# A change to a kernel

A Trainium2 kernel in raw Bass. Each change is traced through the code before it is run; then its result is given, and at the end why.

## The inputs

From the reference program:

~~~python
kernel_name = 'mk_decoder_preln_d4_seqx_r8_7ec63b'
~~~

The reference program's inputs, by name, type and shape:

~~~text
x: float32 [1, 1024, 128]
ctx_1024: float32 [1, 6404, 128]
mask_BxS2_bf1: bool [1, 6404]
mask_Bx1x1xS2_ik0: int32 [1, 1, 1, 6404]
L0_attn_W_Q: float32 [128, 128]
L0_attn_W_K: float32 [128, 128]
L0_attn_W_V: float32 [128, 128]
L0_attn_W_O: float32 [128, 128]
L0_xattn_Wq: float32 [128, 1024]
L0_xattn_bq: float32 [1024]
L0_xattn_Wk: float32 [128, 1024]
L0_xattn_bk: float32 [1024]
L0_xattn_Wv: float32 [128, 1024]
L0_xattn_bv: float32 [1024]
L0_xattn_Wo: float32 [1024, 128]
L0_xattn_bo: float32 [128]
L0_ffn_w1_w: float32 [512, 128]
L0_ffn_w1_s: float32 [512]
L0_ffn_w2_w: float32 [512, 128]
L0_ffn_w2_s: float32 [512]
L0_ffn_h1_w: float32 [512, 512]
L0_ffn_h1_s: float32 [512]
L0_ffn_h2_w: float32 [512, 512]
L0_ffn_h2_s: float32 [512]
L0_ffn_w3_w: float32 [128, 512]
L0_ffn_w3_s: float32 [128]
L1_attn_Wq: float32 [128, 1024]
L1_attn_bq: float32 [1024]
L1_attn_Wk: float32 [128, 1024]
L1_attn_bk: float32 [1024]
L1_attn_Wv: float32 [128, 1024]
L1_attn_bv: float32 [1024]
L1_attn_Wo: float32 [1024, 128]
L1_attn_bo: float32 [128]
L1_xattn_Wq: float32 [128, 128]
L1_xattn_Wkv: float32 [128, 256]
L1_ffn_W1: float32 [512, 128]
L1_ffn_b1: float32 [512]
L1_ffn_W2: float32 [128, 512]
L1_ffn_b2: float32 [128]
L2_attn_W_in: float32 [192, 128]
L2_attn_W_gate: float32 [192, 128]
L2_attn_conv_w: float32 [192, 1, 4]
L2_attn_conv_b: float32 [192]
L2_attn_W_out: float32 [128, 192]
L2_attn_rg_in_w: float32 [192, 192]
L2_attn_rg_in_b: float32 [192]
L2_attn_rg_gate_w: float32 [192, 192]
L2_attn_rg_gate_b: float32 [192]
L2_attn_forget_lambda: float32 [192]
L2_attn_mlp_gate_w: float32 [192, 128]
L2_attn_mlp_up_w: float32 [192, 128]
L2_attn_mlp_down_w: float32 [128, 192]
L2_attn_norm1_w: float32 [128]
L2_attn_norm2_w: float32 [128]
L2_xattn_Wq: float32 [128, 128]
L2_xattn_Wk: float32 [128, 128]
L2_xattn_Wv: float32 [128, 128]
L2_xattn_Wo: float32 [128, 128]
L2_ffn_sim_matrix: float32 [128, 16]
L2_ffn_gates: float32 [16]
L2_ffn_q_proj: float32 [16, 128, 128]
L2_ffn_k_proj: float32 [16, 128, 128]
L2_ffn_v_proj: float32 [16, 128, 128]
L2_ffn_o_proj: float32 [16, 128, 128]
L3_attn_W_Q: float32 [8, 16, 16]
L3_attn_W_K: float32 [8, 16, 16]
L3_attn_W_V: float32 [8, 16, 16]
L3_attn_W_G: float32 [128, 128]
L3_attn_W_O: float32 [128, 128]
L3_attn_gn_weight: float32 [128]
L3_attn_gn_bias: float32 [128]
L3_xattn_Wq: float32 [128, 128]
L3_xattn_bq: float32 [128]
L3_xattn_Wk: float32 [128, 128]
L3_xattn_bk: float32 [128]
L3_xattn_Wv: float32 [128, 128]
L3_xattn_bv: float32 [128]
L3_xattn_Wo: float32 [128, 128]
L3_xattn_bo: float32 [128]
L3_ffn_gate: float32 [128, 8]
L3_ffn_experts_w1: float32 [8, 128, 512]
L3_ffn_experts_w2: float32 [8, 512, 128]
L3_ffn_experts_w3: float32 [8, 128, 512]
~~~

## The kernel

This version passes the check below. Parts that the changes do not touch are left out, as marked.

~~~python
from contextlib import ExitStack
import math
import numpy as np
import concourse.bass as bass
from concourse import mybir
F32 = mybir.dt.float32
BF16 = mybir.dt.bfloat16
I32 = mybir.dt.int32
U32 = mybir.dt.uint32
ALU = mybir.AluOpType
ACT = mybir.ActivationFunctionType
AX = mybir.AxisListType.X
D = 128
S = 1024
HALF = 512
TOK_TILES = S // 128
CHUNK = 512
# ... lines 18 to 22 left out
class Signal:
    def __init__(self, sem):
        self.sem, self.n, self.base = sem, 0, 0
    def up(self):
        self.n += 1
        return self.sem, 1
# ... lines 29 to 31 left out
    def at(self, k):
        assert k > 0
        return self.sem, self.base + k
# ... lines 35 to 37 left out
    def all(self):
        return self.sem, self.n
class Kernel:
    def __init__(self, nc, ctx):
        self.nc, self.ctx, self.semaphores, self.idle, self.tiles = nc, ctx, {}, [], 0
        self.ps = ctx.enter_context(nc.psum_tensor("ps", [128, 8, HALF], F32))
    def named(self, name):
        if name not in self.semaphores:
            self.semaphores[name] = self.idle.pop(0) if self.idle else Signal(self.ctx.enter_context(self.nc.semaphore(f"{name}_{self.tiles}")))
# ... lines 47 to 55 left out
    def tile(self, stack, name, shape, dt=F32):
        self.tiles += 1
        return stack.enter_context(self.nc.sbuf_tensor(f"{name}_{self.tiles}", list(shape), dt))
    def load(self, stack, arrived, name, src, shape=None, dt=F32):
# ... lines 60 to 62 left out
    def barrier(self, *landed):
        for sig in landed:
            self.nc.sync.wait_ge(*sig.all())
        self.nc.all_engine_barrier()
def layer_norm(k, src, dst, tmp, center=True, weight=None, after=None):
    nc, ps, C = k.nc, k.ps, k.consts
# ... lines 69 to 71 left out
    def pe():
        if center:
            for h, sl in enumerate(HALVES):
                if after:
                    nc.tensor.wait_ge(*after[h])
                nc.tensor.matmul(ps[:, h, :], lhsT=C.mean[:], rhs=src[:, sl], start=True, stop=True).then_inc(*mean_done.up())
        for h, sl in enumerate(HALVES):
            nc.tensor.wait_ge(*squared.at(h + 1))
            nc.tensor.matmul(ps[:, 2 + h, :], lhsT=C.mean[:], rhs=tmp[:, sl], start=True, stop=True).then_inc(*var_done.up())
    def act():
# ... lines 82 to 87 left out
        for h, sl in enumerate(HALVES):
            nc.scalar.wait_ge(*var_done.at(h + 1))
            nc.scalar.activation(tmp[:, sl], ps[:, 2 + h, :], ACT.Sqrt, bias=C.eps[:, 0:1]).then_inc(*rooted.up())
# ... lines 91 to 107 left out
def ffn_ternary_gated(k, io, X, stack):
    nc, ps = k.nc, k.ps
    F = io["L0_ffn_w1_w"].shape[1]
    T = F // 128
    arrived, gate_mm, gated, up_mm, upped, one_mm, first, two_mm, second, down_mm, x_added = k(
# ... lines 113 to 121 left out
    for e in (nc.tensor, nc.scalar, nc.vector):
        e.wait_ge(*arrived.all())
    def pe():
# ... lines 125 to 142 left out
        for half, sl in enumerate(HALVES):
            nc.tensor.wait_ge(*first.at((half + 1) * T))
# ... lines 145 to 153 left out
    def act():
        for half, sl in enumerate(HALVES):
            for m in range(T):
                nc.scalar.wait_ge(*gate_mm.at(half * T + m + 1))
                nc.scalar.activation(a[:, m, sl], ps[:, 4 + m, :], ACT.Silu, scale=s1[:, m:m + 1]).then_inc(*gated.up())
        for half, sl in enumerate(HALVES):
            for m in range(T):
                nc.scalar.wait_ge(*one_mm.at(half * T + m + 1))
                nc.scalar.activation(b[:, m, sl], ps[:, 4 - 4 * half + m, :], ACT.Gelu, scale=t1[:, m:m + 1]).then_inc(*first.up())
        for half, sl in enumerate(HALVES):
            for m in range(T):
                nc.scalar.wait_ge(*two_mm.at(half * T + m + 1))
                nc.scalar.activation(a[:, m, sl], ps[:, 4 - 4 * half + m, :], ACT.Gelu, scale=t2[:, m:m + 1]).then_inc(*second.up())
# ... lines 167 to 178 left out
def ternary(k, arrived, w, work, s, bank, name):
    nc, ps = k.nc, k.ps
    summed, mean_of, ternarized = k(name + "_summed", name + "_mean", name + "_step")
    n = w.shape[-1]
    def pe():
        nc.tensor.wait_ge(*summed.at(1))
        nc.tensor.matmul(ps[:, bank, 0:1], lhsT=k.consts.mean[:], rhs=s[:, 0:1], start=True, stop=True).then_inc(*mean_of.up())
# ... lines 186 to 204 left out
def ffn_ternary_gelu(k, io, X, stack):
    nc, ps = k.nc, k.ps
# ... lines 207 to 217 left out
    nc.scalar.wait_ge(*arrived.all())
    first = ternary(k, arrived.all(), w1[:], work[:, 0, :], s[:, 0, :], 4, "w1")
    second = ternary(k, arrived.all(), w2[:].rearrange("p k n -> p (k n)"), work[:, 1, :], s[:, 1, :], 5, "w2")
    def pe():
        nc.tensor.wait_ge(*first)
# ... lines 223 to 232 left out
    def act():
        for half, sl in enumerate(HALVES):
            for m in range(T):
                nc.scalar.wait_ge(*hid_mm.at(half * T + m + 1))
                nc.scalar.activation(a[:, m, sl], ps[:, 4 - 4 * half + m, :], ACT.Gelu, bias=b1[:, m:m + 1]).then_inc(*hidden.up())
# ... lines 238 to 244 left out
def recurrent_block(k, io, X, stack):
    nc, ps = k.nc, k.ps
# ... lines 247 to 264 left out
    for e in (nc.tensor, nc.scalar, nc.vector):
        e.wait_ge(*arrived.all())
    def decay_act():
        nc.scalar.activation(c[:, 0, :], lam[:], ACT.Abs).then_inc(*softplus.up())
        nc.scalar.wait_ge(*softplus.at(1))
        nc.scalar.activation(c[:, 0, :], c[:, 0, :], ACT.Exp, scale=-1.0).then_inc(*softplus.up())
        nc.scalar.wait_ge(*softplus.at(2))
        nc.scalar.activation(c[:, 0, :], c[:, 0, :], ACT.Ln, bias=1.0).then_inc(*softplus.up())
# ... lines 273 to 303 left out
    def gates_act():
# ... lines 305 to 312 left out
        for half, sl in enumerate(HALVES):
            for m in range(T):
                nc.scalar.wait_ge(*rg_mm.at(2 * half + m + 1))
                nc.scalar.activation(rg[:, m, sl], ps[0:R, 4 + 2 * half + m, :], ACT.Sigmoid, bias=gate_b[:, m:m + 1]).then_inc(*rg_done.up())
        for half, sl in enumerate(HALVES):
            for m in range(T):
                nc.scalar.wait_ge(*ig_mm.at(2 * half + m + 1))
                nc.scalar.activation(ig[:, m, sl], ps[0:R, 2 * half + m, :], ACT.Sigmoid, bias=in_b[:, m:m + 1]).then_inc(*ig_done.up())
        nc.scalar.wait_ge(*decay_set.at(2))
        nc.scalar.wait_ge(*rg_done.at(4))
        for m in range(T):
            nc.scalar.activation(rg[:, m, :], rg[:, m, :], ACT.Exp, scale=c[:, 1, m:m + 1]).then_inc(*decayed.up())
# ... lines 325 to 327 left out
        for m in range(T):
            nc.scalar.wait_ge(*beta_step.at(m + 1))
            nc.scalar.activation(t1[:, m, :], t1[:, m, :], ACT.Sqrt, scale=-1.0, bias=k.consts.one_eps[0:R, 0:1]).then_inc(*beta_set.up())
# ... lines 331 to 400 left out
    nc, ps = k.nc, k.ps
# ... lines 402 to 423 left out
def spread_rows(k, rows, sel, n, dst, after):
    nc, ps = k.nc, k.ps
    spread_mm, spread = k("spread_mm", "spread")
    def pe():
        for mark in after:
            nc.tensor.wait_ge(*mark)
        for m in range(n):
            for h, sl in enumerate(HALVES):
# ... lines 432 to 434 left out
                nc.tensor.matmul(ps[:, 4 + i % 4, :], lhsT=sel[:, m, :], rhs=rows[:, sl], start=True, stop=True).then_inc(*spread_mm.up())
# ... lines 436 to 444 left out
def ffn_experts(k, io, X, stack):
    nc, ps = k.nc, k.ps
# ... lines 447 to 458 left out
    top, both = k.tile(stack, "top", [128, TOK_TILES, 8]), k.tile(stack, "both", [128, TOK_TILES, 2])
# ... lines 460 to 475 left out
    def route_pe():
        nc.tensor.wait_ge(*gate_in.all())
# ... lines 478 to 573 left out
    nc, ps = k.nc, k.ps
# ... lines 575 to 596 left out
def cosformer(k, io, X, stack):
    nc, ps = k.nc, k.ps
# ... lines 599 to 623 left out
    def constants():
# ... lines 625 to 628 left out
        p.memset(zero_row[:], 0.0).then_inc(*made.up())
        p.wait_ge(*made.at(1))
# ... lines 631 to 637 left out
        copied.then_inc(*made.up())
        for half, sl in enumerate(HALVES):
            nc.tensor.wait_ge(*made.at(2))
# ... lines 641 to 647 left out
    def pe():
# ... lines 649 to 716 left out
        nc.tensor.wait_ge(*arrived.all())
# ... lines 718 to 746 left out
    def act():
# ... lines 748 to 752 left out
        def relate(p, x, dst, bias, b, sig):
# ... lines 754 to 756 left out
            nc.scalar.activation(dst[:, p % 2, :], ps[:, b:b + 2, :].rearrange("p a n -> p (a n)"), ACT.Relu, bias=bias[:, p:p + 1]).then_inc(*sig.up())
        nc.scalar.wait_ge(*arrived.all())
# ... lines 759 to 780 left out
    def dve():
# ... lines 782 to 795 left out
        def scale(p):
# ... lines 797 to 807 left out
        nc.vector.wait_ge(*arrived.all())
# ... lines 809 to 840 left out
def retention(k, io, X, stack):
    nc, ps = k.nc, k.ps
# ... lines 843 to 857 left out
    rows, mine = k.tile(stack, "set_rows", [128, 4, 2]), k.tile(stack, "mine", [128, 2])
    group, mask = k.tile(stack, "group", [128, 8, 16]), k.tile(stack, "mask", [128, HALF])
    zero_row = k.tile(stack, "zero_row", [1, HALF], BF16)
    def constants():
# ... lines 862 to 866 left out
        p.memset(zero_row[:], 0.0).then_inc(*made.up())
        p.wait_ge(*made.at(1))
        p.affine_select(out=rows[:], in_=rows[:], compare_op=ALU.is_ge, fill=0.0, base=0, pattern=[[-32, 4], [-16, 2]], channel_multiplier=1)
        p.affine_select(out=group[:], in_=group[:], compare_op=ALU.is_ge, fill=0.0, base=0, pattern=[[-16, 8], [0, 16]], channel_multiplier=1)
        p.affine_select(out=mask[:, 0:128], in_=mask[:, 0:128], compare_op=ALU.is_ge, fill=0.0, base=0, pattern=[[1, 128]], channel_multiplier=-1).then_inc(*made.up())
        p.wait_ge(*made.at(2))
        p.affine_select(out=rows[:], in_=rows[:], compare_op=ALU.is_ge, fill=0.0, base=15, pattern=[[32, 4], [16, 2]], channel_multiplier=-1)
        p.affine_select(out=group[:], in_=group[:], compare_op=ALU.is_ge, fill=0.0, base=15, pattern=[[16, 8], [0, 16]], channel_multiplier=-1).then_inc(*made.up())
        v.wait_ge(*made.at(3))
        v.tensor_reduce(mine[:], rows[:].rearrange("p a g -> p g a"), AX, ALU.add).then_inc(*sets_ready.up())
    constants()
    normed = layer_norm(k, X, h, tmp)
    def project_pe():
        nc.tensor.wait_ge(*arrived.all())
        nc.tensor.wait_ge(*made.at(3))
# ... lines 882 to 892 left out
    def project_dve():
        nc.vector.wait_ge(*arrived.all())
# ... lines 895 to 908 left out
    def project_act():
        nc.scalar.wait_ge(*made.at(3))
# ... lines 911 to 979 left out
    def act():
# ... lines 981 to 986 left out
        def root(half):
            nc.scalar.wait_ge(*squares_mm.at(half + 1))
            nc.scalar.activation(sq[:, HALVES[half]], ps[:, 6, :], ACT.Sqrt, bias=k.consts.eps[:, 0:1]).then_inc(*rooted.up())
# ... lines 990 to 1004 left out
    def dve():
# ... lines 1006 to 1019 left out
        for n in range(len(units)):
            if diagonal(n):
# ... lines 1022 to 1024 left out
                nc.vector.tensor_tensor(Pr[:, n % 8, :, 0:width(n)], ps[:, 2 * (n % 3):2 * (n % 3) + 2, 0:width(n)],
                                        mask[:, 0:width(n)].unsqueeze(1).to_broadcast([128, 2, width(n)]), ALU.mult).then_inc(*taken_dve.up())
# ... lines 1027 to 1039 left out
def softmax_heads(k, Q, K, values, dv, O, heads, causal, heads_in, stack):
    nc, ps = k.nc, k.ps
# ... lines 1042 to 1063 left out
    def pe():
        for n in range(N + 3):
# ... lines 1066 to 1076 left out
            if 0 <= m < N:
                nc.tensor.wait_ge(*exp_done.at(m + 1))
                for c, count in groups_of(m):
# ... lines 1080 to 1082 left out
                    for j in range(count):
                        t = 4 * c + j
                        mm = nc.tensor.transpose(ps[:, 4 + c, j * 128:(j + 1) * 128], Pq[:, m % 4, t * 128:(t + 1) * 128], k.consts.ident[:])
# ... lines 1086 to 1096 left out
    def copies(e, op, on, n, done):
        for c, count in groups_of(n):
            if on_act(n, c) == on:
# ... lines 1100 to 1102 left out
                op(PT[:, n % 2, c * HALF:c * HALF + count * 128], ps[:, 4 + c, 0:count * 128]).then_inc(*done.up())
    def act():
        for n in range(N + 2):
            if n < N:
# ... lines 1107 to 1111 left out
                nc.scalar.activation(Pq[:, n % 4, 0:width], scores, ACT.Exp, bias=st[:, n % 4, 0:1], accum_out=st[:, n % 4, 1:2]).then_inc(*exp_done.up())
            if n >= 2:
                copies(nc.scalar, nc.scalar.copy, True, n - 2, act_turned)
    def dve():
        for n in range(N + 3):
            if n < N:
# ... lines 1118 to 1120 left out
                if causal:
                    nc.vector.tensor_tensor(scores[:, width - 128:width], scores[:, width - 128:width], k.consts.below[:], ALU.add).then_inc(*shaded.up())
# ... lines 1123 to 1141 left out
class SmallCausal:
    def __init__(self, k, stack):
        nc = k.nc
        made, reduced, self.ready = k("sets_made", "sets_reduced", "sets_ready")
        rows, first = k.tile(stack, "set_rows", [128, 4, 4]), k.tile(stack, "set_first", [128, 4, 4])
        block = k.tile(stack, "set_block", [128, 4, 32])
        self.mine, self.at, self.but = (k.tile(stack, n, [128, 4]) for n in ("mine", "at", "but"))
        self.pick, self.spread = k.tile(stack, "pick", [128, 4, 128]), k.tile(stack, "spread", [128, 4, 4, 32])
        p = nc.gpsimd
        for t in (rows, block):
            p.memset(t[:], 1.0)
        p.memset(first[:], 0.0)
        p.memset(self.pick[:], 0.0)
        p.memset(self.spread[:], 0.0).then_inc(*made.up())
        p.wait_ge(*made.at(1))
        p.affine_select(out=first[:], in_=first[:], compare_op=ALU.not_equal, fill=1.0, base=0, pattern=[[-32, 4], [-8, 4]], channel_multiplier=1)
        p.affine_select(out=rows[:], in_=rows[:], compare_op=ALU.is_ge, fill=0.0, base=0, pattern=[[-32, 4], [-8, 4]], channel_multiplier=1)
        p.affine_select(out=block[:], in_=block[:], compare_op=ALU.is_ge, fill=0.0, base=0, pattern=[[-32, 4], [0, 32]], channel_multiplier=1).then_inc(*made.up())
# ... lines 1160 to 1166 stand in the diff
        v.wait_ge(*reduced.at(1))
        v.tensor_scalar(self.but[:], self.at[:], -1.0, 1.0, ALU.mult, ALU.add)
        for g in range(4):
            v.tensor_scalar(self.pick[:, g, 8 * g:128], k.consts.ident[:, 0:128 - 8 * g], self.mine[:, 0:1], None, ALU.mult)
            last = v.tensor_scalar(self.spread[:, g, :, 8 * g:8 * g + 8], block[:, :, 0:8], self.at[:, 1:2], None, ALU.mult)
        last.then_inc(*self.ready.up())
def causal_attention(k, io, X, stack):
    nc, ps = k.nc, k.ps
    H, d = 16, 8
    arrived, ones_set, qk_mm, rotating, q_set, q16_set, k_set, k16_set = k(
        "weights", "ones_set", "qk_mm", "rotating", "q_set", "q16_set", "k_set", "k16_set")
    maxima_mm, shaded, reduced, negated, turned, rows_set, scored, exp_done, selected, weighed, out_copied, zeroed = k(
        "maxima_mm", "shaded", "reduced", "negated", "turned", "rows_set", "scored", "exp_done", "selected", "weighed", "out_copied", "zeroed")
    sums_mm, inverted, heads_mm, scaled, out_mm, x_added = k("sums_mm", "sums_inverted", "heads_mm", "scaled", "out_mm", "x_added")
    names = ("W_V", "W_Q", "W_Q_turned", "W_K", "W_K_turned", "W_O")
    w = {n: k.load(stack, arrived, n, io["L0_attn_" + n]) for n in names}
    with ExitStack() as early:
        table = {n: k.load(early, arrived, n, io["rope_" + n]) for n in ("q_cos", "q_sin", "k_cos", "k_sin")}
        rotated_k, by_sin = k.tile(early, "rotated_k", [D, S]), k.tile(early, "by_sin", [D, 2, HALF])
    Oc, On, inverse = k.tile(stack, "Oc", [128, 2, 4, HALF]), k.tile(stack, "On", [128, 2, HALF]), k.tile(stack, "inverse", [128, 2, HALF])
    h, tmp = k.tile(stack, "h", [D, S]), k.tile(stack, "tmp", [D, S])
    V = k.tile(stack, "V", [128, TOK_TILES, H, d + 1])
    Qz, Kz = k.tile(stack, "Qz", [128, 4, S]), k.tile(stack, "Kz", [128, 4, S])
    Q16, K16 = k.tile(stack, "Q16", [128, 4, S], BF16), k.tile(stack, "K16", [128, S], BF16)
# ... lines 1191 to 1201 stand in the diff
    row_tile = lambda a: slice(32 * a, 32 * a + 32)
    maxima_units, score_units = [], []
    for b, (c, g) in enumerate(blocks):
        for i in range(4 * c, 4 * c + 4):
            for lo in range(0, 128 * (i + 1), HALF):
                for pair in range(2):
                    n = min(HALF, 128 * (i + 1) - lo)
                    maxima_units.append((b, i, lo, n, pair, lo + n == 128 * (i + 1)))
        for kt in range(4 * c + 4):
# ... lines 1211 to 1217 left out
        ms = m_of[b + 1] if b < 7 else []
        n = len(s_of[b])
        for x in range(0, n, 2):
            if x < n - 2:
                plan += [("maxima", m) for m in ms[len(ms) * x // (n - 2):len(ms) * (x + 2) // (n - 2)]]
            elif b < 7:
                plan.append(("turn", b + 1))
            plan += [("scores", s_of[b][x]), ("scores", s_of[b][x + 1])]
    diagonals_m = [n for n, u in enumerate(maxima_units) if u[5]]
# ... lines 1227 to 1233 stand in the diff
            for n, name in enumerate(("W_Q", "W_Q_turned", "W_K", "W_K_turned")):
                nc.tensor.matmul(ps[:, 4 * half + n, :], lhsT=w[name][:], rhs=h[:, sl], start=True, stop=True).then_inc(*qk_mm.up())
    def project_dve():
        nc.vector.wait_ge(*arrived.all())
        for half, sl in enumerate(HALVES):
            for n, x in enumerate("qk"):
                i = 3 * (2 * half + n)
                nc.vector.wait_ge(*qk_mm.at(4 * half + 2 * n + 2))
                nc.vector.tensor_tensor(raw[x][:, sl], ps[:, 4 * half + 2 * n, :], table[x + "_cos"][:, sl], ALU.mult).then_inc(*rotating.up())
# ... lines 1243 to 1246 left out
                nc.vector.tensor_tensor(raw[x][:, sl], raw[x][:, sl], by_sin[:, n, :], ALU.add).then_inc(*rotating.up())
            nc.vector.wait_ge(*sets.ready.at(1))
            nc.vector.wait_ge(*rotating.at(6 * half + 3))
            for g in range(4):
                nc.vector.tensor_scalar(Qz[:, g, sl], raw["q"][:, sl], sets.mine[:, g:g + 1], None, ALU.mult).then_inc(*q_set.up())
    def project_act():
        nc.scalar.wait_ge(*sets.ready.at(1))
        for half, sl in enumerate(HALVES):
            nc.scalar.wait_ge(*rotating.at(6 * half + 6))
            nc.scalar.copy(K16[:, sl], raw["k"][:, sl]).then_inc(*k16_set.up())
            for g in range(4):
                nc.scalar.wait_ge(*q_set.at(4 * half + g + 1))
                nc.scalar.copy(Q16[:, g, sl], Qz[:, g, sl]).then_inc(*q16_set.up())
                nc.scalar.activation(Kz[:, g, sl], raw["k"][:, sl], ACT.Identity, bias=sets.at[:, spare(g):spare(g) + 1], scale=sets.but[:, spare(g):spare(g) + 1]).then_inc(*k_set.up())
# ... lines 1261 to 1266 stand in the diff
            nc.tensor.wait_ge(*taken[slot])
            taken[slot] = when_free
        def maxima(n, slot):
            b, i, lo, width, pair, _ = maxima_units[n]
            c, g = blocks[b]
            if n == m_of[b][0]:
                nc.tensor.wait_ge(*q16_set.at(4 * c + g + 1))
                nc.tensor.wait_ge(*k16_set.at(c + 1))
            take(slot, reduced.at(n + 1))
# ... lines 1276 to 1279 left out
        def turn(b, slot):
            nc.tensor.wait_ge(*(reduced.at(m_of[b][-1] + 1) if b < 4 else negated.at(b - 3)))
            take(slot, rows_set.at(b + 1))
            for i in range(4):
                mm = nc.tensor.matmul(ps[:, 2 * slot, i * 128:(i + 1) * 128], lhsT=mz[:, blocks[b][1], i].rearrange("p a r -> p (a r)"), rhs=k.consts.ident[:], start=True, stop=True)
# ... lines 1285 to 1317 left out
        spread = sets.spread[:].rearrange("p g a r -> p g (a r)")
        nc.tensor.wait_ge(*zeroed.at(1))
        done = 0
        for u, (kind, n) in enumerate(plan):
# ... lines 1322 to 1325 left out
            else:
# ... lines 1327 to 1333 left out
                if n == last_unit[6] + 12:
                    nc.tensor.wait_ge(*inverted.at(1))
                    gather(0, sets.pick, 6, range(4), True, heads_mm)
# ... lines 1337 to 1342 left out
        gather(1, sets.pick, 2, range(3), False, None)
        gather(1, spread, 0, (3,), True, sums_mm)
        gather(1, sets.pick, 2, (3,), True, heads_mm)
# ... lines 1346 to 1368 left out
    def dve():
        below = k.consts.below[:].unsqueeze(1).to_broadcast([128, 2, 128])
        for u, (kind, n) in enumerate(plan):
            banks = slice(2 * (u % 3), 2 * (u % 3) + 2)
            if kind == "maxima":
# ... lines 1374 to 1383 left out
                last.then_inc(*reduced.up())
                if k.masked and b in (6, 7):
                    x = m_of[b].index(n)
                    if b == 6 and x < k.context.chunks:
                        k.masked.keep()
                    if b == 7 and x % 2 and x // 2 < len(k.masked.spans):
                        k.masked.add_up()
            elif kind == "turn":
                c, g = blocks[n]
                if c == 1:
                    nc.vector.wait_ge(*reduced.at(m_of[n][-1] + 1))
# ... lines 1395 to 1397 left out
        if k.masked:
# ... lines 1399 to 1415 left out
def attention_of_experts(k, io, X, stack):
    nc, ps = k.nc, k.ps
# ... lines 1418 to 1420 left out
     norm_rooted, step, topped, exped, scaled, project_mm, moved, values_turned, values) = k(
# ... lines 1422 to 1450 left out
    for e in (nc.tensor, nc.scalar, nc.vector):
        e.wait_ge(*arrived.all())
    normed = layer_norm(k, X, h, tmp)
    def route_pe():
        nc.tensor.matmul(ps[:, 4, 0:E], lhsT=k.consts.ones[0:1, :], rhs=gates[0:1, :], start=True, stop=True).then_inc(*gates_mm.up())
        nc.tensor.wait_ge(*sim_squared.at(1))
        nc.tensor.matmul(ps[:, 5, 0:E], lhsT=k.consts.mean[:], rhs=g[:, 0, :], start=True, stop=True).then_inc(*sim_mm.up())
# ... lines 1458 to 1465 left out
    def route_act():
# ... lines 1467 to 1473 left out
        nc.scalar.activation(g[:, 1, :], ps[:, 5, 0:E], ACT.Sqrt, scale=float(D)).then_inc(*sim_rooted.up())
# ... lines 1475 to 1554 left out
    def project_act():
        nc.scalar.wait_ge(*project_mm.at(E))
        for n, dst in enumerate((Q, K, Vt)):
            for half, sl in enumerate(HALVES):
                nc.scalar.activation(dst[:, 0, sl], ps[:, 2 * n + half, :], ACT.Copy, scale=1.0 / math.sqrt(D) if n == 0 else 1.0).then_inc(*moved.up())
        for half in range(2):
            nc.scalar.wait_ge(*values_turned.at(half + 1))
            nc.scalar.copy(V[:, 4 * half:4 * half + 4, :], ps[:, 6 + half, :].rearrange("p (j d) -> p j d", d=D)).then_inc(*values.up())
# ... lines 1563 to 1597 left out
def cross_1(k, io, X, stack):
    nc, ps, ctx = k.nc, k.ps, k.context
    scale = 1.0 / math.sqrt(D)
# ... lines 1601 to 1617 left out
    tiles = [(2 * u, 2 * u + 1) for u in range(full // 2)]
# ... lines 1619 to 1627 left out
    def constants():
# ... lines 1629 to 1631 left out
        nc.gpsimd.wait_ge(*ctx.arrived.all())
# ... lines 1633 to 1637 left out
    def query_pe():
        nc.tensor.wait_ge(*arrived.all())
        nc.tensor.transpose(ps[:, 6, 0:128], wk[:], k.consts.ident[:]).then_inc(*turned_mm.up())
# ... lines 1641 to 1656 left out
    def query_dve():
        for half, sl in enumerate(HALVES):
            nc.vector.wait_ge(*absorbed_mm.at(half + 1))
            nc.vector.tensor_scalar(Q[:, sl], ps[:, half, :], scale, None, ALU.mult).then_inc(*query_set.up())
# ... lines 1661 to 1663 left out
    def pe():
# ... lines 1665 to 1683 left out
        def rows(half):
# ... lines 1685 to 1722 left out
        nc.tensor.wait_ge(*ctx.arrived.all())
# ... lines 1724 to 1730 left out
        for n in range(2 * U):
            half, u = n // U, n % U
            if n == 0:
                rows(0)
            scores(n)
            if half == 0:
                for m in range(M + M * u // (U - 3), M + min(M, M * (u + 1) // (U - 3))):
                    maxima(m)
                if u == U - 2:
                    rows(1)
# ... lines 1741 to 1748 left out
    def act():
# ... lines 1750 to 1752 left out
        for n in range(2 * U):
# ... lines 1754 to 1761 left out
            r, count = rows_of(tiles[u][0]), len(tiles[u])
            nc.scalar.activation(Pr[0:r, n % 4, 0:count, :].rearrange("p a n -> p (a n)"), ps[0:r, 2 * (n % 2):2 * (n % 2) + count, :].rearrange("p a n -> p (a n)"),
# ... lines 1764 to 1767 left out
    def pool():
        done = 0
        for n in range(2 * U):
# ... lines 1771 to 1773 left out
            r, count = rows_of(tiles[u][0]), len(tiles[u])
            into, src = Ps[0:r, half, 0:count, :], Pr[0:r, n % 4, 0:count, :]
# ... lines 1776 to 1782 left out
    def dve():
        def maxima(m):
# ... lines 1785 to 1787 left out
            nc.vector.tensor_reduce(red[:, half, i, s:s + 1], ps[:, b:b + 2, :].rearrange("p a n -> p (a n)")[:, 0:n], AX, ALU.max, negate=True).then_inc(*reduced.up())
        def parts(half):
            nc.vector.wait_ge(*reduced.at(M * (half + 1)))
# ... lines 1791 to 1813 left out
class Context:
    def __init__(self, k, io, stack):
# ... lines 1816 to 1819 left out
        self.tiles = -(-self.n_keys // 128)
# ... lines 1821 to 1825 left out
    def tiles_in(self, c):
        return min(TPC, self.tiles - TPC * c)
    def keys_in(self, c):
        return min(CHUNK, self.n_keys - CHUNK * c)
class MaskedContext:
    def __init__(self, k, io, ctx):
        nc = k.nc
        self.k, self.ctx, self.stack, self.early = k, ctx, ExitStack(), ExitStack()
        mask, n, tiles = io["mask_BxS2_bf1"], ctx.n_keys, ctx.tiles
        full, rest = n // 128, n % 128
        self.spread_in, self.tiles_in, self.padded, self.kept, self.dropped, self.added, self.mean_set, self.replaced, self.step, self.counted, self.bias_set = k.keep(
            "mask_spread_in", "mask_tiles_in", "mask_padded", "mask_kept", "mask_dropped", "mask_added", "mask_mean", "mask_replaced", "mask_step", "mask_counted", "mask_bias")
        self.t, self.bias = k.tile(self.stack, "ctx_masked", [128, ctx.padded]), k.tile(self.stack, "key_bias", [128, tiles])
        self.mask, self.drop = (k.tile(self.early, name, [128, ctx.padded], mask.dtype) for name in ("mask", "mask_drop"))
        raw, by_tile = k.tile(self.early, "raw", [tiles, 128], mask.dtype), k.tile(self.early, "by_tile", [tiles, 128])
        self.sums, self.stats = k.tile(self.early, "sums", [128, 8]), k.tile(self.early, "stats", [128, 4])
        self.spans = [(lo, min(2 * CHUNK, n - lo)) for lo in range(0, n, 2 * CHUNK)]
        nc.vector.memset(self.stats[:], 0.0)
        nc.vector.memset(self.mask[:, n:ctx.padded], 1)
        nc.vector.memset(raw[:], 0).then_inc(*self.padded.up())
        nc.scalar.wait_ge(*self.padded.at(1))
        nc.scalar.dma_start(raw[0:full, :], mask[0:full * 128].rearrange("(c n) -> c n", n=128)).then_inc(*self.tiles_in.dma())
# ... lines 1848 to 1855 stand in the diff
        nc.vector.tensor_reduce(self.stats[0:tiles, 0:1], by_tile[:], AX, ALU.add).then_inc(*self.step.up())
# ... lines 1857 to 1872 stand in the diff
        c, v = self.n_kept, self.k.nc.vector
        if c == 0:
            v.wait_ge(*self.ctx.arrived.all())
            v.wait_ge(*self.spread_in.all())
        v.tensor_tensor(self.t[:, self.chunk(c)], self.ctx.t[:, self.chunk(c)], self.mask[:, self.chunk(c)], ALU.mult).then_inc(*self.kept.up())
        self.n_kept += 1
    def add_up(self):
        u, v = self.n_added, self.k.nc.vector
        lo, n = self.spans[u]
        v.wait_ge(*self.kept.at(-(-(lo + n) // CHUNK)))
        v.tensor_reduce(self.sums[:, u:u + 1], self.t[:, lo:lo + n], AX, ALU.add).then_inc(*self.added.up())
        self.n_added += 1
    def mean(self):
        v, U = self.k.nc.vector, len(self.spans)
        v.wait_ge(*self.added.at(U))
        v.tensor_reduce(self.stats[:, 2:3], self.sums[:, 0:U], AX, ALU.add).then_inc(*self.mean_set.up())
        v.wait_ge(*self.mean_set.at(1))
        v.wait_ge(*self.step.at(5))
        v.tensor_tensor(self.stats[:, 3:4], self.stats[:, 2:3], self.stats[:, 1:2], ALU.mult).then_inc(*self.mean_set.up())
    def replace(self):
        c, v = self.n_replaced, self.k.nc.vector
        sl = self.chunk(c)
        if c == 0:
            v.wait_ge(*self.kept.at(self.ctx.chunks))
            v.wait_ge(*self.mean_set.at(2))
            v.wait_ge(*self.dropped.at(1))
        v.scalar_tensor_tensor(self.t[:, sl], self.drop[:, sl], self.stats[:, 3:4], self.t[:, sl], ALU.mult, ALU.add).then_inc(*self.replaced.up())
# ... lines 1900 to 1905 stand in the diff
            self.add_up()
            if self.n_added == len(self.spans):
                self.mean()
        for _ in range(self.n_replaced, self.ctx.chunks):
            self.replace()
        if some:
            self.k.barrier(self.spread_in, self.tiles_in)
        self.early.close()
def cross_0(k, io, X, stack):
    nc, ps, ctx = k.nc, k.ps, k.context
    P, C, KT, d = 8, ctx.chunks, ctx.tiles, 64
    N, LAG = P * C, C + 1
    scale = 1.0 / math.sqrt(d)
    k.masked.left()
    (weights, zeroed, constant_mm, constant_set, reduced, key_mm, value_mm, query_mm, maxima_mm, rows_mm, sums_mm, out_mm, key_set, key_copied, value_set,
     query_set, query_copied, rows_step, rows_set, sums_set, scored, exp_done, weighed, acc_copied, summed0, summed1, inverse_step, x_added) = k(
        "weights", "zeroed", "constant_mm", "constant_set", "reduced", "key_mm", "value_mm", "query_mm", "maxima_mm", "rows_mm", "sums_mm", "out_mm", "key_set",
# ... lines 1923 to 1927 left out
    wo = k.load(stack, weights, "wo", io["L0_xattn_Wo"].rearrange("(k p) n -> p k n", p=128), [128, P, D])
    h = k.tile(stack, "h", [D, S])
    masked, key_bias = k.masked.t, k.masked.bias
# ... lines 1931 to 1946 left out
    for e in (nc.tensor, nc.scalar, nc.vector):
        e.wait_ge(*weights.all())
# ... lines 1949 to 1954 left out
    def taken_off(i, q):
        if i < C and q in by_act:
            return copied.at(len(by_act) * i + by_act.index(q) + 1)
        return reduced.at((8 - len(by_act)) * min(i, C) + (sum(x not in by_act for x in range(q + 1)) if i < C else 8 * (i - C) + q + 1))
    def others_at(g, s):
        return [(item, p) for item, p in ((item, pair_for(g, s, turn, step)) for item, turn, step in
                (("queries", -1, 1), ("rows", C, 1), ("sums", LAG + C, 1), ("output", LAG + C + 2, 2))) if p is not None]
# ... lines 1962 to 1969 left out
    def pe():
# ... lines 1971 to 2015 left out
        def keys_and_values(i, j):
            take_banks(4, *([key_copied.at(i + 1)] if i < N else []), *([value_set.at(j + 1)] if 0 <= j < N else []))
            if i < N:
                p, c = i // C, i % C
                nc.tensor.matmul(ps[:, 4, :], lhsT=wk[:, p * 128:(p + 1) * 128], rhs=masked[:, c * CHUNK:(c + 1) * CHUNK], start=True, stop=True).then_inc(*key_mm.up())
# ... lines 2021 to 2031 left out
        def rows(p):
            take_banks(4, rows_set.at(p + 1))
            nc.tensor.wait_ge(*rows_step.at(3 * p + 3))
            for q in range(8):
                for a in range(2):
                    mm = nc.tensor.matmul(ps[head(a), 4 + q // 4, (q % 4) * 128:(q % 4 + 1) * 128], lhsT=mz[:, q, a, :], rhs=k.consts.ident16[:], start=True, stop=True)
# ... lines 2038 to 2086 left out
    def act():
        def exponential(j, s, half):
# ... lines 2089 to 2097 left out
            nc.scalar.activation(Pr[:, t % 4, half].rearrange("p a n -> p (a n)"), ps[:, 2 * half:2 * half + 2, :].rearrange("p a n -> p (a n)"), ACT.Exp,
                                 bias=key_bias[:, kt:kt + 1]).then_inc(*exp_done.up())
        pair = ps[:, 4:6, :].rearrange("p a n -> p (a n)")
        for g, j, steps in turns():
            for s in range(steps):
# ... lines 2103 to 2112 left out
                if s == 0 and g + 1 < N:
# ... lines 2114 to 2117 left out
                    nc.scalar.activation(Kr[:, i % 16, :], ps[:, 4, :], ACT.Identity, bias=bk[:, i // C:i // C + 1]).then_inc(*key_set.up())
                    if i >= 2:
                        nc.scalar.wait_ge(*maxima_mm.at(8 * (i - 1)))
                    nc.scalar.activation(Kb[:, i % 2, :], ps[:, 4, :], ACT.Identity, bias=bk[:, i // C:i // C + 1]).then_inc(*key_copied.up())
# ... lines 2122 to 2145 left out
    def dve():
# ... lines 2147 to 2155 left out
        both = ps[:, 4:6, :]
# ... lines 2157 to 2168 left out
        for g, j, steps in turns():
            for s in range(steps):
                for q in maxima_at(g, s, steps):
# ... lines 2172 to 2179 left out
                    nc.vector.tensor_reduce(red[:, g // C % 2, q, :, g % C], ps[:, maxima_bank(g, s, steps, q):maxima_bank(g, s, steps, q) + 2, 0:ctx.keys_in(g % C)], AX, ALU.max).then_inc(*reduced.up())
                p = pair_for(g, s, -1, 1)
                if p is not None:
# ... lines 2183 to 2186 left out
                    nc.vector.tensor_scalar(Q[:, p % 3, :], both.rearrange("p a n -> p (a n)"), bq[:, p:p + 1], scale, ALU.add, ALU.mult).then_inc(*query_set.up())
# ... lines 2188 to 2260 left out
        self.k, self.io, self.name, self.softmax, self.masked, self.w, self.bias, self.out = k, io, name, softmax, masked, w, bias, out
        self.H, self.d, self.dv = 16, 8, 9 if softmax else 8
        self.rows = 52 if softmax else 48
# ... lines 2264 to 2280 left out
def small_fetch(k, A, Kp, p, key_in, lo=0, hi=None):
    nc, sl = k.nc, slice(lo, hi or k.context.padded)
    for a in range(2):
        for first, last, t0, t1 in A.term_rows():
            nc.sync.dma_start(Kp[64 * a + first:64 * a + last, p % 3, sl], A.K[t0:t1, 2 * p + a, :, sl]).then_inc(*key_in.dma())
        if A.softmax:
            nc.sync.dma_start(Kp[64 * a + 32:64 * a + 36, p % 3, sl], A.key_rows[:, sl]).then_inc(*key_in.dma())
def small_prepare(k, A, X, Q, Kp, stack):
    nc, ps, ctx, io = k.nc, k.ps, k.context, A.io
    C, T = ctx.chunks, ctx.tiles
    (weights, query_mm, query_out, query_split, query_stored, rows_set, mask_in, spread_in, mask_padded, mask_step, rows_stored, keep_set) = k(
        "weights", "query_mm", "query_out", "query_split", "query_stored", "query_rows", "mask_in", "spread_in", "mask_padded", "mask_step", "rows_stored", "keep_set")
# ... lines 2293 to 2303 left out
    if A.softmax:
        src, fill = A.masked
        full, left = ctx.n_keys // CHUNK, ctx.n_keys % CHUNK
        m, t, raw = k.tile(stack, "mask", [C, CHUNK]), k.tile(stack, "mask_rest", [C, CHUNK]), k.tile(stack, "mask_raw", [C, CHUNK], src.dtype)
# ... lines 2308 to 2310 left out
    def pe():
        nc.tensor.wait_ge(*weights.all())
# ... lines 2313 to 2315 left out
        nc.tensor.wait_ge(*ctx.arrived.all())
# ... lines 2317 to 2341 left out
    def dve():
        def query_parts():
            nc.vector.wait_ge(*weights.all())
            for half, sl in enumerate(HALVES):
                nc.vector.wait_ge(*query_mm.at(half + 1))
                nc.vector.tensor_scalar(Qf[:, sl], ps[:, 4 + half, :], bq[:, 0:1] if A.bias else 0.0, 1.0 / math.sqrt(A.d), ALU.add, ALU.mult).then_inc(*query_out.up())
# ... lines 2348 to 2357 left out
        def mask_rows():
# ... lines 2359 to 2366 left out
            nc.vector.tensor_copy(m[:], raw[:]).then_inc(*mask_step.up())
# ... lines 2368 to 2401 left out
        if A.softmax:
            nc.vector.wait_ge(*spread_in.dmas(1))
# ... lines 2404 to 2411 left out
    def pool():
        if A.softmax:
            nc.gpsimd.memset(raw[:], 0).then_inc(*mask_padded.up())
            nc.gpsimd.memset(spread[:, ctx.n_keys:ctx.padded], 0).then_inc(*mask_padded.up())
            nc.gpsimd.wait_ge(*weights.all())
            nc.gpsimd.tensor_copy(A.V[:, :, :, 8], valid[:, 0:T].unsqueeze(2).to_broadcast([128, T, A.H])).then_inc(*valid_set.up())
    def sp():
# ... lines 2419 to 2427 left out
        if A.softmax:
            nc.sync.wait_ge(*mask_padded.at(2))
            nc.sync.dma_start(raw[0:full, :], src[0:full * CHUNK].rearrange("(c n) -> c n", n=CHUNK)).then_inc(*mask_in.dma())
            nc.sync.dma_start(raw[full:full + 1, 0:left], src[full * CHUNK:ctx.n_keys].unsqueeze(0)).then_inc(*mask_in.dma())
            nc.sync.dma_start(spread[:, 0:ctx.n_keys], src.unsqueeze(0).to_broadcast([128, ctx.n_keys])).then_inc(*spread_in.dma())
# ... lines 2433 to 2440 left out
        for c in range(C):
            store(c)
            if c == 2:
                nc.sync.wait_ge(*query_stored.all())
                for p in range(8):
                    for a in range(2):
                        for first, last, t0, t1 in A.term_rows():
                            nc.sync.dma_start(Q[64 * a + first:64 * a + last, p, :], A.Q[t0:t1, 2 * p + a]).then_inc(*A.query_in.dma())
                if A.softmax:
                    nc.sync.wait_ge(*rows_stored.all())
# ... lines 2451 to 2460 left out
    k.barrier(weights, *([mask_in, spread_in, rows_stored] if A.softmax else []), query_stored, *key_stored, A.query_in)
def small_softmax(k, A, Q, Kp, stack):
    nc, ps, ctx = k.nc, k.ps, k.context
    P, C, KT = 8, ctx.chunks, ctx.tiles
    N, LAG = P * C, C + 1
    scored, exp_done, weighed, maxima_mm, reduced, merged, rows_step, rows_mm, rows_set, out_copied, out_stored0, out_stored1, zeroed = k(
# ... lines 2467 to 2506 left out
    def pe():
# ... lines 2508 to 2512 left out
        def maxima(i, u):
            first, n, b = units(i)[u]
# ... lines 2515 to 2547 left out
        def rows(p):
# ... lines 2549 to 2596 left out
    def dve():
        nc.vector.memset(zero_row[:], 0.0).then_inc(*zeroed.up())
        for g in range(N):
            if g >= 2:
                nc.vector.wait_ge(*merged.at(g - 1))
            for u, (first, n, b) in enumerate(units(g)):
                nc.vector.wait_ge(*maxima_mm.at(unit_number(g, u) + 1))
                nc.vector.tensor_reduce(red_flat[:, g % 2, first:first + n], ps[:, b:b + n, 0:ctx.keys_in(g % C)], AX, ALU.max).then_inc(*reduced.up())
            nc.vector.wait_ge(*reduced.at(unit_number(g + 1, 0)))
# ... lines 2606 to 2625 left out
def small_sigmoid(k, A, Q, Kp, stack):
    nc, ps, ctx = k.nc, k.ps, k.context
    P, KT = 8, ctx.tiles
    T = P * KT
    first = lambda u: 7 * (u // 2) + 4 * (u % 2)
# ... lines 2631 to 2690 left out
    def act():
        done = 0
        for u in range(U):
            n = min(first(u + 1), 4 * T) - first(u)
            nc.scalar.wait_ge(*scored.at(u + 1))
            if u >= 6:
                nc.scalar.wait_ge(*weighed.at((first(u) + n - 1 - 21) // 4 + 1))
# ... lines 2698 to 2712 left out
def small_output(k, A, X, stack):
    nc, ps, io = k.nc, k.ps, A.io
# ... lines 2715 to 2731 left out
    def dve():
# ... lines 2733 to 2735 left out
        nc.vector.wait_ge(*weights.all())
# ... lines 2737 to 2750 left out
    def pe():
        nc.tensor.wait_ge(*weights.all())
# ... lines 2753 to 2778 left out
class Constants:
    def __init__(self, k, stack):
        nc = k.nc
        made, copied = k("made", "copied")
        self.mean, self.ident = k.tile(stack, "mean", [128, 128]), k.tile(stack, "ident", [128, 128])
        self.eps, self.one_eps = k.tile(stack, "eps", [128, 1]), k.tile(stack, "one_eps", [128, 1])
        self.zero = k.tile(stack, "zero", [1, HALF])
        self.ones, self.ones_col, self.ones16 = k.tile(stack, "ones", [1, 128]), k.tile(stack, "ones_col", [128, 1]), k.tile(stack, "ones16", [128, 16])
# ... lines 2787 to 2793 left out
        nc.gpsimd.memset(self.below[:], 0.0).then_inc(*made.up())
        nc.gpsimd.wait_ge(*made.at(1))
        nc.gpsimd.affine_select(out=self.ident[:], in_=self.ident[:], compare_op=ALU.not_equal, fill=1.0, base=0,
                                pattern=[[-1, 128]], channel_multiplier=1).then_inc(*made.up())
# ... lines 2798 to 2801 left out
        nc.vector.wait_ge(*made.at(2))
        nc.vector.tensor_copy(self.ident16[:], self.ident[:]).then_inc(*copied.up())
# ... lines 2804 to 2808 left out
        k.consts = Constants(k, ctx)
        k.context = Context(k, io, ctx) if {1, 4, 7, 10} & set(layers) else None
        k.masked = MaskedContext(k, io, k.context) if 1 in layers else None
# ... lines 2812 to 2874 left out
def tables():
# ... lines 2876 to 2889 left out
    scale = (np.arange(0, d, 2) + 0.4 * d) / (1.4 * d)
# ... lines 2891 to 2913 left out
~~~

## The check

Each version is built for the chip and then run in the instruction-level simulator with its race detector on. The run must end, and the outputs must be finite and agree with the reference within bounds. A version can fail by a data race, a semaphore race, a deadlock, NaN or inf, wrong values, a read of memory that it has not written, or a refusal by the build. The simulator fills memory that was never written with NaN and refuses most reads of bytes that still belong to an earlier tile.

## Change 1, to the kernel above

~~~diff
--- before.py
+++ after.py
@@ -1160,7 +1160,10 @@
         p.wait_ge(*made.at(2))
         p.affine_select(out=rows[:], in_=rows[:], compare_op=ALU.is_ge, fill=0.0, base=7, pattern=[[32, 4], [8, 4]], channel_multiplier=-1)
         p.affine_select(out=block[:], in_=block[:], compare_op=ALU.is_ge, fill=0.0, base=31, pattern=[[32, 4], [0, 32]], channel_multiplier=-1).then_inc(*made.up())
-        v = nc.vector
+        self.k, self.rows, self.first, self.block, self.made, self.reduced = k, rows, first, block, made, reduced
+    def finish(self):
+        k, rows, first, block, made, reduced = self.k, self.rows, self.first, self.block, self.made, self.reduced
+        v = k.nc.vector
         v.wait_ge(*made.at(3))
         v.tensor_reduce(self.mine[:], rows[:].rearrange("p a g -> p g a"), AX, ALU.add)
         v.tensor_reduce(self.at[:], first[:].rearrange("p a g -> p g a"), AX, ALU.add).then_inc(*reduced.up())
@@ -1191,11 +1194,12 @@
     Pr = k.tile(stack, "Pr", [128, 8, 2, HALF])
     mz, red = k.tile(stack, "mz", [128, 4, 4, 4, 32]), k.tile(stack, "red", [128, 2, 2, 4, 4])
     zero_row = k.tile(stack, "zero_row", [1, HALF], BF16)
+    sets = SmallCausal(k, stack)
     nc.gpsimd.memset(V[:, :, :, d:d + 1], 1.0)
     nc.gpsimd.memset(mz[:], 0.0)
     nc.gpsimd.memset(zero_row[:], 0.0).then_inc(*zeroed.up())
-    sets = SmallCausal(k, stack)
     normed = layer_norm(k, X, h, tmp)
+    sets.finish()
     raw = {"q": tmp, "k": rotated_k}
     blocks = [(c, g) for c in range(2) for g in range(4)]
     spare = lambda g: (g + 1) % 4
@@ -1227,7 +1231,12 @@
     diagonals_s = [n for n, u in enumerate(score_units) if u[5]]
     last_unit = [max(s_of[b]) for b in range(8)]
     values = values_by_token(k, h, w["W_V"], H, d, V, [arrived.all(), normed[0], normed[1]])
+    if k.masked:
+        k.masked.count()
     def project_pe():
+        if k.masked:
+            nc.tensor.wait_ge(*k.masked.step.at(4))
+            nc.tensor.wait_ge(*k.masked.bias_set.at(1))
         for half, sl in enumerate(HALVES):
             if half:
                 nc.tensor.wait_ge(*values)
@@ -1261,6 +1270,8 @@
     project_pe()
     project_dve()
     project_act()
+    if k.masked:
+        k.masked.drops()
     def pe():
         taken = [rotating.at(6), rotating.at(6), rotating.at(12)]
         def take(slot, when_free):
@@ -1848,8 +1859,10 @@
         if rest:
             nc.scalar.dma_start(raw[full:full + 1, 0:rest], mask[full * 128:n].unsqueeze(0)).then_inc(*self.tiles_in.dma())
         nc.scalar.dma_start(self.mask[:, 0:n], mask.unsqueeze(0).to_broadcast([128, n])).then_inc(*self.spread_in.dma())
-        nc.scalar.wait_ge(*self.spread_in.all())
-        nc.scalar.activation(self.drop[:], self.mask[:], ACT.Identity, bias=k.consts.ones_col[:, 0:1], scale=-1.0).then_inc(*self.dropped.up())
+        self.raw, self.by_tile, self.n_tiles = raw, by_tile, tiles
+        self.n_kept = self.n_added = self.n_replaced = 0
+    def count(self):
+        k, nc, raw, by_tile, tiles = self.k, self.k.nc, self.raw, self.by_tile, self.n_tiles
         nc.vector.wait_ge(*self.tiles_in.all())
         nc.vector.tensor_scalar(by_tile[:], raw[:], 0.0, None, ALU.not_equal).then_inc(*self.step.up())
         nc.vector.wait_ge(*self.step.at(1))
@@ -1857,16 +1870,19 @@
         nc.vector.wait_ge(*self.step.at(2))
         nc.vector.tensor_scalar(by_tile[:], raw[:], 0.0, MASKED, ALU.is_equal, ALU.mult).then_inc(*self.step.up())
         nc.tensor.wait_ge(*self.step.at(2))
-        nc.tensor.matmul(k.ps[:, 7, 0:1], lhsT=k.consts.mean[:], rhs=self.stats[:, 0:1], start=True, stop=True).then_inc(*self.counted.up())
+        nc.tensor.matmul(k.ps[:, 0, 0:1], lhsT=k.consts.mean[:], rhs=self.stats[:, 0:1], start=True, stop=True).then_inc(*self.counted.up())
         nc.tensor.wait_ge(*self.step.at(3))
-        nc.tensor.transpose(k.ps[:, 6, 0:tiles], by_tile[:], k.consts.ident[0:tiles, 0:tiles]).then_inc(*self.counted.up())
+        nc.tensor.transpose(k.ps[:, 1, 0:tiles], by_tile[:], k.consts.ident[0:tiles, 0:tiles]).then_inc(*self.counted.up())
         nc.vector.wait_ge(*self.counted.at(1))
-        nc.vector.tensor_scalar(self.stats[:, 1:2], k.ps[:, 7, 0:1], float(D), 1.0, ALU.mult, ALU.max).then_inc(*self.step.up())
+        nc.vector.tensor_scalar(self.stats[:, 1:2], k.ps[:, 0, 0:1], float(D), 1.0, ALU.mult, ALU.max).then_inc(*self.step.up())
         nc.vector.wait_ge(*self.step.at(4))
         nc.vector.reciprocal(self.stats[:, 1:2], self.stats[:, 1:2]).then_inc(*self.step.up())
         nc.vector.wait_ge(*self.counted.at(2))
         nc.vector.tensor_copy(self.bias[:], k.ps[:, 6, 0:tiles]).then_inc(*self.bias_set.up())
-        self.n_kept = self.n_added = self.n_replaced = 0
+    def drops(self):
+        k, nc = self.k, self.k.nc
+        nc.scalar.wait_ge(*self.spread_in.all())
+        nc.scalar.activation(self.drop[:], self.mask[:], ACT.Identity, bias=k.consts.ones_col[:, 0:1], scale=-1.0).then_inc(*self.dropped.up())
     def chunk(self, c):
         return slice(c * CHUNK, (c + 1) * CHUNK)
     def keep(self):
@@ -1900,6 +1916,9 @@
         self.n_replaced += 1
     def left(self):
         some = self.n_replaced < self.ctx.chunks
+        if not self.bias_set.n:
+            self.count()
+            self.drops()
         for _ in range(self.n_kept, self.ctx.chunks):
             self.keep()
         for _ in range(self.n_added, len(self.spans)):
~~~

### Trace

1. The hunks in order.
 - `SmallCausal.__init__` stops after the Pool work. The Vector part becomes `finish()`, using the stored `rows`, `first`, `block`, `made`, `reduced`.
 - `causal_attention`: `SmallCausal(k, stack)` goes before the memsets of `V`, `mz`, `zero_row`. `sets.finish()` goes after `layer_norm`.
 - `k.masked.count()` goes after `values_by_token`. `project_pe` gains waits on `step.at(4)` and `bias_set.at(1)`.
 - `k.masked.drops()` goes after `project_act()`.
 - `MaskedContext.__init__` ends after its DMAs. The counters `n_kept`, `n_added`, `n_replaced` are set there.
 - `count()` holds the Vector and TensorE work. The count matmul moves from bank 7 to bank 0, and the transpose from bank 6 to bank 1. Of the two Vector readers, the first now names `k.ps[:, 0, 0:1]`; the second is an unchanged context line.
 - `drops()` holds the ScalarE negation of the mask.
 - `left()` calls both when `bias_set.n` is 0.

2. Is everything `finish()` uses ready? Pool makes `made` 1, 2, 3 in order, with a wait between each pair of steps. `v.wait_ge(*made.at(3))` covers `rows` and `block`. `first` was finished in the step that raised `made` to 2, which Pool's wait for 2 orders before 3. `self.pick` and `self.spread` are cleared before `made` 1. The local names are all unpacked in the first line of `finish`. `project_dve` and `project_act` still wait on `sets.ready.at(1)`. This closes.

3. Does delaying the memsets of `V`, `mz`, `zero_row` expose a reader? They still raise `zeroed`, and `pe()` has `nc.tensor.wait_ge(*zeroed.at(1))` ahead of the plan. The ones go to column `d` of `V`, apart from the value columns 0 to 7. The Vector writes into `mz` come after reductions of what that TensorE stream produces. This closes on the printed wait.

4. Can moving `count()` deadlock? On TensorE the order is layer norm, values, count matmul, transpose, project. On Vector it is layer norm, finish, any values work, count. The count matmul waits `step` 2, made by Vector from `tiles_in` alone. The transpose waits `step` 3, which Vector reaches before its first wait on `counted`. `project_pe` then waits `step` 4 and `bias_set` 1, which need `counted` 1 and 2, already issued on TensorE. No cycle appears in the printed lines; the body of `values_by_token` is left out.

5. Are banks 0 and 1 free for the count? Layer norm uses `ps[:, h, :]` and `ps[:, 2 + h, :]`, thus banks 0 to 3. `values_by_token` is given `[arrived.all(), normed[0], normed[1]]`, so its TensorE work is meant to follow both normalised halves, after which the mean banks have been read. `project_pe` half 0 writes banks 0 to 3 only after the two new waits: `step` 4 is completion of the bank 0 read. Both one-matmul groups use start and stop, in different banks. The writes are sound.

6. Does each Vector reader follow its producer's bank? First: `matmul(k.ps[:, 0, 0:1], ...)`, `wait_ge(*self.counted.at(1))`, then `tensor_scalar(self.stats[:, 1:2], k.ps[:, 0, 0:1], ...)`. These agree. Second: `transpose(k.ps[:, 1, 0:tiles], by_tile[:], ...)`, `wait_ge(*self.counted.at(2))`, then `tensor_copy(self.bias[:], k.ps[:, 6, 0:tiles])`. The producer writes bank 1 and the reader reads bank 6. The semaphore value is right, but the bytes are not the transposed mask. Nothing printed reads bank 1 before project half 0 overwrites it with `W_Q_turned` output.

7. What does bank 6 hold then? The old transpose into it is gone. `project_pe` half 1 writes banks 4 to 7, but only after `bias_set.at(1)`. That half also has `nc.tensor.wait_ge(*values)`, so the values occupy some of banks 4 to 7; which of them stands in left-out lines. If bank 6 is one, the copy reads value projections, which are finite. If no earlier instruction wrote it, the copy reads unwritten memory. The transfer of the count to banks 0 and 1 fits the first reading: banks 6 and 7 are in use at this point, so finite values are the likelier contents.

8. Is that read a race? If values matmuls wrote bank 6, they stand before the transpose on TensorE, and the Trainium skill's page on TensorE states that matmuls start and complete in program order. `counted.at(2)` therefore orders those writes before the copy. The next printed writes of bank 6 are behind `bias_set.at(1)`. A ScalarE evacuation of the same bank could meet the Vector read; the PSUM page counts even two reads of one bank and quadrant as a collision. Who evacuates the values is not printed, so this stays possible only.

9. Does the wrong bias reach the output? `key_bias = k.masked.bias` in `cross_0`, and `ACT.Exp` takes `bias=key_bias[:, kt:kt + 1]` for every key tile. The intended contents are 0 for kept keys and `MASKED` for dropped ones. With projected values instead, dropped keys re-enter the sums and kept keys get per-key factors exp(value). That alters every cross-attention output by far more than rounding.

10. Are the remaining moves sound? `drops()` waits `spread_in.all()`; the padding of `self.mask` precedes the raw memset whose `padded` the ScalarE queue waited on in the constructor. `replace` waits `dropped.at(1)` and `mean` waits `step.at(5)`, both still produced. `left()` calls `count` only when `bias_set.n` is 0, so the path through causal attention does not count twice. On the fallback path the same bank 6 read remains.

11. Weighing: the mismatch between bank 1 written and bank 6 read is certain on every schedule. Its form depends on bank 6's prior contents; finite value projections are most likely, giving a wrong key bias and wrong attention outputs. An unwritten read is the second possibility, a bank conflict the third. The forecast is wrong values.

Verdict before the run: it gives wrong values (chance of passing: 3 in 100).

### Result

The version failed with a data race.

~~~text
PsumBankConflict: PSUM bank conflict (core 0): DVE READ(ps) and the earlier Activation READ(ps) both use PSUM bank 6, partitions 0-31, and nothing orders them: the earlier instruction is Activation instruction #14 and engine DVE is only synchronized with Activation instructions through #11.
Prior Instruction I-196 : ACT TensorCopy wait:S[value_mm_55]>=7 out=[dt.float32@V_39_set+864:[[1152, 128], [9, 16], [1, 8]]] in=[dt.float32@ps_set+3072:[[4096, 128], [1, 128]]]  update:S[values_55]++1
Current Instruction I-214 : DVE TensorCopy wait:S[mask_counted]>=2 out=[dt.float32@key_bias_15_set:[[51, 128], [1, 51]]] in=[dt.float32@ps_set+3072:[[4096, 128], [1, 51]]]  update:S[mask_bias]++1
~~~

## Trying a fix

Step 6 found the mismatch and step 8 the collision: DVE's I-214, waiting for mask_counted 2, reads bank 6 beside Activation's value copy I-196, synchronized only through #11. The bias copy must read bank 1, where the transpose writes. No other printed count access names an old bank.

~~~diff
--- before.py
+++ after.py
@@ -1879,5 +1879,5 @@
         nc.vector.reciprocal(self.stats[:, 1:2], self.stats[:, 1:2]).then_inc(*self.step.up())
         nc.vector.wait_ge(*self.counted.at(2))
-        nc.vector.tensor_copy(self.bias[:], k.ps[:, 6, 0:tiles]).then_inc(*self.bias_set.up())
+        nc.vector.tensor_copy(self.bias[:], k.ps[:, 1, 0:tiles]).then_inc(*self.bias_set.up())
     def drops(self):
         k, nc = self.k, self.k.nc
~~~

The copy now reads the transposed mask in bank 1 after `counted` 2, and `project_pe` overwrites that bank only after `bias_set` 1. Bank 6 is left to the value copies. The main risk is a wait missing in the left-out lines for banks 0 and 1, or a later fault around the delayed `drops()`. The layer norm and both new waits make these unlikely, so a pass is expected. Chance of passing: 90 in 100.

The patched version passed the check.

The pass confirms that reading bank 1 removes the reported conflict and keeps the checked outputs within bounds; the patched version was not run on a chip. It cures the fault, since the copy now reads what the transpose wrote, behind the same wait. No order is added and no part of the change is given up. Moving the transpose back to bank 6 would need an extra wait for the value copies.

## Why change 1 failed

The rule is in the Trainium skill's page on PSUM: two engines may not access one bank and quadrant unordered, reads against reads included. A wait raised by a write to bank 1 gives by itself no order against ScalarE's reading of bank 6.

Before the change the transpose and its reader both named bank 6, and both were issued in the constructor of `MaskedContext`, ahead of the value projections.

The fault would also show on a chip. The copy takes the wrong bytes as `key_bias` on every schedule; and if the two reads overlap, that page gives `PSUM_COLLISION` with mostly wrong data.

The trace in hindsight. Step 6 found the faulty line and step 8 named the exact hazard, a ScalarE evacuation of bank 6 meeting the Vector read, but left it as "possible only". Step 11 then ranked "a bank conflict the third" behind wrong values. Step 8's reason was that the evacuating engine is not printed; the message objects because "nothing orders them", before any output is compared.

The evacuating engine stands in left-out lines, but the printed code showed that the wait in front of the reader, `counted.at(2)`, is raised by a transpose into bank 1, with no printed order from whoever empties bank 6. It also showed `project_pe` waiting on `values` only at half 1, after the count, so nothing printed on TensorE passes on the end of the evacuation. If any engine but Vector emptied bank 6, a conflict was to be expected first. Step 7's unwritten-memory reading did not occur: I-196 waits for `value_mm_55` to reach 7 before it reads that bank. Step 11's wrong bias is real, but the failing run reports no comparison of outputs.

To carry over. To carry over: when a matmul or transpose moves to another PSUM bank, check that each reader's bank moved with it; if one stayed, its wait orders it after the write to the new bank and after TensorE's earlier writes, but not after what another engine does in the old one unless TensorE had waited for that, so look for any other engine still reading or writing the old bank, since an unordered pair is reported before values are compared.
